# A change to a kernel

A Trainium2 kernel in raw Bass. Each change is traced through the code before it is run; then its result is given, and at the end why.

## The inputs

The reference program's inputs, by name, type and shape:

~~~text
L0_attn_u: float32 [4, 256, 256]
L0_attn_W_in: float32 [256, 1288]
L0_attn_conv_w: float32 [4, 768]
L0_attn_conv_b: float32 [768]
L0_attn_dt_bias: float32 [8]
L0_attn_A_log: float32 [8]
L0_attn_D: float32 [8]
L0_attn_norm_scale: float32 [512]
L0_attn_W_out: float32 [512, 256]
L0_ffn_wg: float32 [8, 256]
L0_ffn_w1: float32 [8, 256, 352]
L0_ffn_w2: float32 [8, 176, 256]
~~~

## The kernel

This version passes the check below. Parts that the changes do not touch are left out, as marked.

~~~python
from contextlib import ExitStack
import numpy as np
import concourse.bass as bass
from concourse import mybir
F32 = mybir.dt.float32
F32R = mybir.dt.float32r
BF16 = mybir.dt.bfloat16
I32 = mybir.dt.int32
U32 = mybir.dt.uint32
ALU = mybir.AluOpType
ACT = mybir.ActivationFunctionType
AX = mybir.AxisListType
P = 128
XG = 6
LEAD = 3
LANE_DVE = 13
YB = 3
BIG = 4096.0
ROUND = 12582912.0
EPS = 1e-5
TOPK_EPS = 1e-20
ATANH = [1.0 / (2 * i + 1) for i in range(8)]
class Chain:
    def __init__(self, sem):
        self.sem, self.n = sem, 0
    def add(self, ins):
        ins.then_inc(self.sem, 1)
        self.n += 1
def build(nc, u_in, w_in, conv_w, conv_b, dt_bias, a_log, d_skip, norm_scale, w_out, wg_t, w1, w2, out):
    T, D = u_in.shape
    NT = T // P
    KD = D // P
    E, _, FF = w1.shape
    F = FF // 2
    FH = F // 2
    DI = w_out.shape[0]
    KI = DI // P
    NHEADS = a_log.shape[1]
    HD = DI // NHEADS
    CONVD = conv_w.shape[1]
    NC = CONVD // P
    TAPS = conv_w.shape[2]
    NPROJ = w_in.shape[1]
    SEQ = 2 * P
    NH = T // 512
    UNITS = 2 * NT + E - 1
    TK = 2 * NT
    EG = 2
    NWG = E // EG
    NW2 = 2
    NWP = NWG // 2
    SEG1, SEG2 = EG * KD * FF, E // NW2 * 2 * D
    ORDER = [KI, KI + 1] + list(range(KI))
    WARM = 7
    DT_AT = 4
    Z_AT = [1, 2, 4, 5, 7, 9, 10, 11]
    xn_dram = nc.dram_tensor("xn_rows", (T, D), F32, kind="Internal").ap()
    y_dram = nc.dram_tensor("y_rows", (2 * T, D), F32, kind="Internal").ap()
    ctx = ExitStack()
    with ctx:
        def sb(name, shape, dt=F32):
            return ctx.enter_context(nc.sbuf_tensor(name, shape, dt))
        def sem(name):
            return ctx.enter_context(nc.semaphore(name))
        W1F, W2F = E * KD * FF, E * 2 * D
        x_sb = sb("x_sb", [P, NT, D])
        w1h = sb("w1h", [P, W1F], F32R)
        w2h = sb("w2h", [FH, W2F], F32R)
        with nc.sbuf_tensor("segl", [P, 2, NHEADS, P], F32R) as segl:
            pass
        winh = sb("winh", [P, KD, NPROJ], F32R)
        wouth = sb("wouth", [P, KI, D], F32R)
        def landing(name, shape):
            with nc.sbuf_tensor(name + "s", shape, F32) as raw:
                pass
            return raw, sb(name + "l", shape, F32R)
        w1s, w1l = landing("w1", [P, W1F])
        w2s, w2l = landing("w2", [FH, W2F])
        with nc.sbuf_tensor("xn_late", [P, NT, D], F32) as xn_late:
            pass
        wins, winl = landing("win", [P, KD, NPROJ])
        wouts, woutl = landing("wout", [P, KI, D])
        ident = sb("ident", [P, P])
        tri = sb("tri", [P, P])
        after = sb("after", [P, P], F32R)
# ... lines 86 to 99 left out
        wsum = sb("wsum", [P, NT])
        wrec = sb("wrec", [P, NT])
        cw = sb("cw", [P, 2, NT])
        tl = sb("tl", [P, E])
        tr = sb("tr", [P, E])
# ... lines 105 to 125 left out
        with nc.sbuf_tensor("xn", [P, NT, D], F32) as xn:
            pass
        segh = sb("segh", [P, 2, NHEADS, P], F32R)
        with ExitStack() as ffn:
            def fb(name, shape, dt=F32):
                return ffn.enter_context(nc.sbuf_tensor(name, shape, dt))
# ... lines 132 to 140 left out
            grec = fb("grec", [P, NT])
            sc = fb("sc", [P, 2, NT])
            top = fb("top", [P, NT, 8])
            topi = fb("topi", [P, NT, 8], U32)
# ... lines 145 to 159 left out
        with nc.sbuf_tensor("xTh", [P, NT, KD, P], F32R) as xTh, nc.sbuf_tensor("xTl", [P, NT, KD, P], F32R) as xTl:
# ... lines 161 to 180 left out
        with nc.sbuf_tensor("dt_rows", [NHEADS, T], F32) as dt_rows:
# ... lines 182 to 187 left out
        with nc.sbuf_tensor("tap2", [P, 2, 512], F32) as tap2:
# ... lines 189 to 194 left out
        bank = [ctx.enter_context(nc.psum_tensor(f"bank{i}", [P, 512], F32)) for i in range(8)]
        ps_turn = [bank[0], bank[1], bank[2]]
        GT = NT // 2
        ps_log = [bank[3 + i][:, 0:GT * E].rearrange("p (t e) -> p t e", t=GT) for i in range(2)]
        ps_rank = bank[6][:, 0:NT * E].rearrange("p (t e) -> p t e", t=NT)
        ps_cnt = bank[7][:, 0:E]
        ps_tab = bank[5][:, 0:3 * UNITS]
        ps_xt = [bank[0][:, 0:D], bank[1][:, 0:D]]
        ps_h = [bank[2][:, 0:FF], bank[3][:, 0:FF]]
        ps_y = [bank[4][:, 0:D], bank[5][:, 0:D]]
        ps_gt = [bank[6][0:FH, 0:2 * P], bank[7][0:FH, 0:2 * P]]
        ps_proj = [bank[3], bank[4]]
        ps_z = [bank[5], bank[6]]
        TH = NT * NHEADS
        ps_dtrow = [bank[7][0:NHEADS, :], bank[2][0:NHEADS, :]]
        ps_dt, ps_cum, ps_end = (bank[7][:, i * TH:(i + 1) * TH] for i in range(3))
        ps_xtok = bank[0]
        ps_btok, ps_cb = bank[1][:, 0:P], bank[1][:, P:2 * P]
        ps_seg = [bank[2], bank[3]]
        ps_ydiag = bank[4]
        ps_yt = bank[5]
        ps_state = ps_yoff = bank[6]
        ps_o = bank[7][:, 0:D]
        ld_x = [sem(f"ld_x{i}") for i in range(2)]
        ld_wg = sem("ld_wg")
        ld_small = sem("ld_small")
        ld_w1 = [sem(f"ld_w1_{i}") for i in range(NWG)]
        ld_w2 = [sem(f"ld_w2_{i}") for i in range(NW2)]
        ld_win = sem("ld_win")
        ld_wout = sem("ld_wout")
        consts = sem("consts")
        w_hi = sem("w_hi")
        w_lo = sem("w_lo")
        w_lo_pool = sem("w_lo_pool")
        wout_scaled = sem("wout_scaled")
        dve_own = sem("dve_own")
# ... lines 231 to 237 left out
        xt_ready = sem("xt_ready")
        xtl_ready = sem("xtl_ready")
        logits_ready = sem("logits_ready")
        gate_in = sem("gate_in")
        gate_exp = sem("gate_exp")
        mask_ready = sem("mask_ready")
        rank_ready = sem("rank_ready")
        units_ready = sem("units_ready")
        lo_ready = sem("lo_ready")
        tab_rows = sem("tab_rows")
        tab_tiles = sem("tab_tiles")
        lane_in = sem("lane_in")
        lane_in_pool = sem("lane_in_pool")
        tab_ready = sem("tab_ready")
        idx_ready = sem("idx_ready")
        rows_ready = sem("rows_ready")
        expert_ready = sem("expert_ready")
        xg_landed = [sem(f"xg_landed{i}") for i in range(XG)]
        uxt_psum = sem("uxt_psum")
        uxh_ready = sem("uxh_ready")
        uxl_ready = sem("uxl_ready")
        h_ready = sem("h_ready")
        sl_ready = sem("sl_ready")
        g_ready = sem("g_ready")
        gt_psum = sem("gt_psum")
        gth_ready = sem("gth_ready")
        gtl_ready = sem("gtl_ready")
        y_psum = sem("y_psum")
        y_ready = sem("y_ready")
        y_stored = [sem(f"y_stored{i}") for i in range(YB)]
        y_back = [sem(f"y_back{i}") for i in range(4)]
        y_scaled = sem("y_scaled")
        x_part = sem("x_part")
        x_done = sem("x_done")
        shift_ready = sem("shift_ready")
        out_stored = sem("out_stored")
        proj_psum = sem("proj_psum")
        tap_ready = sem("tap_ready")
        conv_sum = sem("conv_sum")
        conv_full = sem("conv_full")
        conv_ready = sem("conv_ready")
        z_psum = sem("z_psum")
        z_ready = sem("z_ready")
        dtrow_psum = sem("dtrow_psum")
        dtrow_ready = sem("dtrow_ready")
        dt_psum = sem("dt_psum")
        dt_in = sem("dt_in")
        dt_exp = sem("dt_exp")
        a_exp = sem("a_exp")
        da_ready = sem("da_ready")
        cum_psum = sem("cum_psum")
        cum_exp = sem("cum_exp")
        xtok_psum = sem("xtok_psum")
        cb_psum = sem("cb_psum")
        da_split = sem("da_split")
        seg_in = sem("seg_in")
        seg_low_first = sem("seg_low_first")
        seg_low_in = sem("seg_low_in")
        seg_psum = sem("seg_psum")
        xs_ready = sem("xs_ready")
        btok_ready = sem("btok_ready")
        dec_ready = sem("dec_ready")
        cbm_ready = sem("cbm_ready")
# ... lines 301 to 319 left out
        N_CONST = 11
        N_SMALL = 6
        block = ctx.enter_context(nc.Block())
        @block.sync
        def _(sp):
# ... lines 325 to 334 left out
            w2v = w2.rearrange("e (j p) d -> p e j d", p=FH)
            w2sv = w2s[:, :].rearrange("p (e j d) -> p e j d", e=E, j=2)
            for e in range(E):
                sp.dma_start(w2sv[:, e, :, :], w2v[:, e, :, :]).then_inc(ld_w2[e // (E // NW2)], 16)
            def store_rows(q, src):
                for i in range(NT // 2):
                    sp.wait_ge(xn_ready, NT * q + 2 * i + 2)
                    dst = xn_dram[2 * i * P:2 * (i + 1) * P, :].rearrange("(t p) d -> p t d", p=P)
                    sp.dma_start(dst, src[:, 2 * i:2 * i + 2, :]).then_inc(xn_stored, 16)
# ... lines 344 to 369 left out
        def _(pool):
            own = Chain(pool_own)
            def select(dst, fill, compare, pattern, base, mult):
                pool.affine_select(out=dst, in_=dst, compare_op=compare, fill=fill, base=base,
                                   pattern=pattern, channel_multiplier=mult).then_inc(consts, 1)
# ... lines 375 to 396 left out
            def deviation(q, i):
                n = NT // 2 * q + i
                pool.wait_ge(var_ready, n + 1)
                pool.tensor_tensor(rstd[:, 2 * i:2 * i + 2], vare[:, 2 * i:2 * i + 2], mhalf[:, 0:2], ALU.pow)\
                    .then_inc(rstd_ready, 1)
# ... lines 402 to 411 left out
            def scatter(f, s):
                u = f * UNITS + s
                if s == 0:
                    pool.wait_ge(rows_ready, f + 1)
                pool.wait_ge(y_ready, u + 1)
                pool.indirect_dma_start(y_dram, bass.IndirectOffsetOnAxis(ap=sidx[:, s:s + 1], axis=0),
                                        yo[:, u % YB, :], None, bounds_check=2 * T - 1, oob_is_err=False)\
                    .then_inc(y_stored[u % YB], 16)
            def lanes_of_slots(f):
                pool.wait_ge(lo_ready, f + 1)
                for i in range(LANE_DVE, TK):
                    pool.tensor_scalar(lane_oh[:, i, :], lanes16[:, :], lo[:, i:i + 1], None, ALU.is_equal)\
                        .then_inc(lane_in_pool, 1)
            def moe(f):
                for s in range(XG + LEAD):
                    gather(f, s)
                for s in range(UNITS):
                    scatter(f, s)
                    if s + XG + LEAD < UNITS:
                        gather(f, s + XG + LEAD)
            def low_part(l, s_, h, at, n):
                pool.wait_ge(w_hi, n)
                pool.tensor_tensor(l[:, at], s_[:, at], h[:, at].bitcast(F32), ALU.subtract)\
                    .then_inc(w_lo_pool, 1)
            def seg_input(t):
# ... lines 437 to 444 left out
            def skip_input(t):
                pool.wait_ge(xs_ready, t + 1)
                if t >= 1:
                    pool.wait_ge(yd_used, t)
                pool.tensor_tensor(xd[:, :].rearrange("p (h d) -> p h d", h=NHEADS),
                                   xs[:, :].rearrange("p (h d) -> p h d", h=NHEADS),
                                   dsk[:, :].unsqueeze(2).broadcast_to([P, NHEADS, HD]), ALU.mult)\
                    .then_inc(xd_ready, 1)
# ... lines 453 to 462 left out
            def add_tap(n):
                h, c = divmod(n, NC)
                pool.wait_ge(conv_sum, n + 1)
                dst = conv[:, ORDER[c], 512 * h:512 * (h + 1)].rearrange("p (b s) -> p b s", s=SEQ)[:, :, 1:SEQ]
                src = tap2[:, n % 2, :].rearrange("p (b s) -> p b s", s=SEQ)[:, :, 0:SEQ - 1]
                pool.tensor_tensor(dst, dst, src, ALU.add).then_inc(conv_full, 1)
            def add_first(f, t):
                pool.wait_ge(y_scaled, (NT - 2) * f + t - 1)
                pool.tensor_tensor(x_sb[:, t, :], x_sb[:, t, :], yin[:, 0, t, :], ALU.add).then_inc(x_part, 1)
            def y_deviation(t):
                pool.wait_ge(vy_ready, t + 1)
                pool.tensor_tensor(ry[:, t:t + 1], vy[:, t:t + 1], mhalf[:, 0:1], ALU.pow)\
                    .then_inc(ry_ready, 1)
            pool.wait_ge(consts, N_CONST)
            for i in range(NT // 2):
                deviation(0, i)
            for i in range(NWG - NWP, NWG):
                low_part(w1l, w1s, w1h, slice(i * SEG1, (i + 1) * SEG1), i + 1)
            lanes_of_slots(0)
            moe(0)
            for i in range(NT // 2 + 1):
                if 1 <= i < NT // 2:
# ... lines 485 to 492 left out
            for i in range(NT + 3):
# ... lines 494 to 500 left out
                if 2 <= i < NT + 2:
                    y_deviation(i - 2)
                if i >= 4 and i % 2 == 0:
                    deviation(2, i // 2 - 2)
            lanes_of_slots(1)
            moe(1)
            for t in range(2, NT):
                add_first(1, t)
        @block.scalar
        def _(act):
            def turned(q, i):
                act.wait_ge(xt_psum, NT // 2 * q + i + 1)
                dst = (xTh if q == 1 else xT)[:, 2 * i:2 * i + 2, :, :].rearrange("p t k n -> p (t k n)")
                act.activation(dst, ps_turn[i % 3][:, :], ACT.Copy).then_inc(xt_ready, 1)
            def gate(f, i):
                act.wait_ge(gate_in, 2 * f + i + 1)
                at = slice(i * GT, (i + 1) * GT)
                act.activation(ge[:, at, :], gl[:, at, :], ACT.Exp).then_inc(gate_exp, 1)
            def slot_values(f):
                act.wait_ge(units_ready, f + 1)
                act.activation(tab[:, 0, :, :], unit_oh[:, :, :], ACT.Copy, scale=prow[:, 0:1])\
                   .then_inc(tab_rows, 1)
                for c in range(2):
                    at = slice(c * NT, (c + 1) * NT)
                    act.activation(tab[:, 2, at, :], unit_oh[:, at, :], ACT.Copy, scale=float(c * T) - BIG)\
                       .then_inc(tab_rows, 1)
            def high_part(dst, src, ready=None, count=16):
                if ready is not None:
                    act.wait_ge(ready, count)
                act.activation(dst, src, ACT.Copy).then_inc(w_hi, 1)
            def unit_x(f, s):
                u = f * UNITS + s
                act.wait_ge(uxt_psum, u + 1)
                if u >= 2:
                    act.wait_ge(h_ready, u - 1)
                act.activation(uxh[:, u % 2, :, :].rearrange("p k n -> p (k n)"), ps_xt[u % 2], ACT.Copy)\
                    .then_inc(uxh_ready, 1)
            def unit_silu(f, s):
                u = f * UNITS + s
                act.wait_ge(h_ready, u + 1)
                if u >= 2:
                    act.wait_ge(g_ready, u - 1)
                act.activation(sl[:, u % 2, :], ps_h[u % 2][:, 0:F], ACT.Silu).then_inc(sl_ready, 1)
            def unit_g(f, s):
                u = f * UNITS + s
                act.wait_ge(gt_psum, u + 1)
                if u >= 2:
                    act.wait_ge(y_psum, u - 1)
                act.activation(gth[:, u % 2, :, :].rearrange("p k n -> p (k n)"), ps_gt[u % 2], ACT.Copy)\
                    .then_inc(gth_ready, 1)
            def moe(f):
                act.activation(table_call[:, :], mhalf[:, 0:1], ACT.Silu).then_inc(act_own, 1)
                act.wait_ge(act_own, f + 1)
                unit_x(f, 0)
                unit_x(f, 1)
                for s in range(UNITS + 1):
                    if s < UNITS:
                        unit_silu(f, s)
                    if s + 2 < UNITS:
                        unit_x(f, s + 2)
                    if s >= 1:
                        unit_g(f, s - 1)
                    if f == 0 and 4 <= s < 4 + 2 * KD:
                        k, part = divmod(s - 4, 2)
                        at = slice(part * NPROJ // 2, (part + 1) * NPROJ // 2)
                        high_part(winh[:, k, at], wins[:, k, at], ld_win)
                    if f == 0 and 10 <= s < 10 + KI:
                        high_part(wouth[:, s - 10, :], wouts[:, s - 10, :], wout_scaled, s - 9)
            act.wait_ge(consts, N_CONST)
            early = [(w1h[:, i * SEG1:(i + 1) * SEG1], w1s[:, i * SEG1:(i + 1) * SEG1], ld_w1[i], 16 * EG)
                     for i in range(NWG)]
            early += [(w2h[:, i * SEG2:(i + 1) * SEG2], w2s[:, i * SEG2:(i + 1) * SEG2], ld_w2[i],
                       16 * (E // NW2)) for i in range(NW2)]
            turned(0, 0)
            turned(0, 1)
            high_part(*early[0])
            high_part(*early[1])
            turned(0, 2)
            turned(0, 3)
            gate(0, 0)
            high_part(*early[2])
            gate(0, 1)
            for e in early[3:5]:
                high_part(*e)
            slot_values(0)
            for e in early[5:]:
                high_part(*e)
            moe(0)
            def scale_first(f, t):
                act.wait_ge(y_back[t // 2], 32 * (f + 1))
                act.activation(yin[:, 0, t, :], yin[:, 0, t, :], ACT.Copy, scale=cw[:, 0, t:t + 1])\
                   .then_inc(y_scaled, 1)
            def normalise(i):
                act.wait_ge(shift_ready, i + 1)
                for t in (2 * i, 2 * i + 1):
                    act.activation(xn[:, t, :], x_sb[:, t, :], ACT.Identity, bias=shift[:, t:t + 1],
                                   scale=rstd[:, t:t + 1]).then_inc(xn_ready, 1)
            for t in range(2, NT):
                scale_first(0, t)
            for i in range(NT // 2 + 1):
                if i < NT // 2:
                    normalise(i)
                if i >= 1:
                    turned(1, i - 1)
            def tap(n):
                h, c = divmod(n, NC)
                act.wait_ge(proj_psum, n + 1)
                act.activation(conv[:, ORDER[c], 512 * h:512 * (h + 1)], ps_proj[n % 2][:, :], ACT.Copy,
                               scale=cwt[:, ORDER[c], TAPS - 1:TAPS])
                if n >= 2:
                    act.wait_ge(conv_full, n - 1)
                act.activation(tap2[:, n % 2, :], ps_proj[n % 2][:, :], ACT.Copy,
                               scale=cwt[:, ORDER[c], TAPS - 2:TAPS - 1]).then_inc(tap_ready, 1)
            def conv_silu(n):
                h, c = divmod(n, NC)
                act.wait_ge(conv_full, n + 1)
                part = conv[:, ORDER[c], 512 * h:512 * (h + 1)]
                act.activation(part, part, ACT.Silu, bias=cbt[:, ORDER[c]:ORDER[c] + 1]).then_inc(conv_ready, 1)
            def z_silu(t):
                act.wait_ge(z_psum, t + 1)
                act.activation(sz[:, t, :], ps_z[t % 2][:, :], ACT.Silu).then_inc(z_ready, 1)
# ... lines 622 to 631 left out
            def decays(t):
                hh = NHEADS // 2
                for i in range(2):
                    act.wait_ge(seg_psum, 2 * t + i + 1)
                    if t >= 1:
                        act.wait_ge(mm_ready, t)
                    act.activation(dec[:, i * hh:(i + 1) * hh, :].rearrange("p h l -> p (h l)"),
                                   ps_seg[i][:, :], ACT.Exp).then_inc(dec_ready, 1)
            def copy_state(t):
                act.wait_ge(state_psum, t // 2 + 1)
                if t >= 2:
                    act.wait_ge(yoff_psum, t // 2)
                act.activation(state[:, :], ps_state[:, :], ACT.Copy).then_inc(state_ready, 1)
            def squares(t):
                act.wait_ge(yg_ready, t + 1)
                if t >= 1:
                    act.wait_ge(ssq_ready, t)
                act.activation(ysq[:, :], yg[:, t % 2, :], ACT.Square, accum_out=ssq[:, t:t + 1])\
                    .then_inc(ssq_ready, 1)
            def seg_low(t):
                act.wait_ge(seg_psum, 2 * (t - 1))
                for h in range(NHEADS):
                    last = act.activation(segl[:, t % 2, h, :], tri[:, :], ACT.Copy, scale=dal[:, t, h:h + 1])
                last.then_inc(seg_low_in, 1)
            def y_high(t):
                act.wait_ge(yt_psum, t + 1)
                if t >= 1:
                    act.wait_ge(o_psum, t)
                act.activation(yth[:, :, :].rearrange("p k n -> p (k n)"), ps_yt[:, :], ACT.Copy)\
                    .then_inc(yth_ready, 1)
# ... lines 662 to 700 left out
            slot_values(1)
            moe(1)
            for t in range(2, NT):
                scale_first(1, t)
        @block.tensor
        def _(pe):
            def turn(q, i):
                n = NT // 2 * q
                src = xn_late if q == 2 else xn
                pe.wait_ge(xn_ready, NT * q + 2 * i + 2)
                if i >= 3:
                    pe.wait_ge(xt_ready, n + i - 2)
                    if q == 1:
                        pe.wait_ge(xtl_ready, i - 2)
                for j in range(2):
                    for k in range(KD):
                        last = pe.transpose(ps_turn[i % 3][:, (j * KD + k) * P:(j * KD + k + 1) * P],
                                            src[:, 2 * i + j, k * P:(k + 1) * P], ident[:, :])
                last.then_inc(xt_psum, 1)
            def split3(out_ap, pairs):
                n = len(pairs)
                for a in range(3):
                    for i, (lh, ll, rh, rl) in enumerate(pairs):
                        l, r = ((lh, rh), (lh, rl), (ll, rh))[a]
                        last = pe.matmul(out_ap, l, r, start=(a == 0 and i == 0), stop=(a == 2 and i == n - 1))
                return last
            def logits(f, i):
                pe.wait_ge(xt_ready, NT // 2 * 2 * f + i + 1)
                for t in (2 * i, 2 * i + 1):
                    for k in range(KD):
                        last = pe.matmul(ps_log[t // GT][:, t % GT, :], xT[:, t, k, :], wgt[:, k, :],
                                         start=(k == 0), stop=(k == KD - 1))
                last.then_inc(logits_ready, 1)
            def keep_warm(count, free):
                for _ in range(count):
                    pe.matmul(free[:, :], ones16[:, :], ones16[:, 0:1].broadcast_to([P, 512]), start=True, stop=True)
            def route(f):
                pe.wait_ge(mask_ready, 2 * f + 2)
                pe.matmul(ps_rank, before16[:, :], m16[:, NT - 1:2 * NT - 1, :], start=True, stop=False)
                for d in range(1, NT):
                    last = pe.matmul(ps_rank, ones16[:, :], m16[:, NT - 1 - d:2 * NT - 1 - d, :],
                                     start=False, stop=(d == NT - 1))
                for t in range(NT):
                    last = pe.matmul(ps_cnt, ones16[:, :], m16[:, NT - 1 + t, :], start=(t == 0),
                                     stop=(t == NT - 1))
                last.then_inc(rank_ready, 1)
                keep_warm(WARM + 2, bank[4])
                pe.wait_ge(tab_tiles, f + 1)
                pe.wait_ge(tab_rows, 3 * (f + 1))
                for i in range(TK):
                    if i < LANE_DVE:
                        pe.wait_ge(lane_in, LANE_DVE * f + i + 1)
                    else:
                        pe.wait_ge(lane_in_pool, (TK - LANE_DVE) * f + i - LANE_DVE + 1)
                    last = pe.matmul(ps_tab.rearrange("p (a u) -> p a u", a=3), lane_oh[:, i, :], tab[:, :, i, :],
                                     start=(i == 0), stop=(i == TK - 1))
                last.then_inc(tab_ready, 1)
            def unit_turn_x(f, s):
                u = f * UNITS + s
                pe.wait_ge(xg_landed[u % XG], 16 * (u // XG + 1))
                if u >= 2:
                    pe.wait_ge(uxl_ready, u - 1)
                for k in range(KD):
                    last = pe.transpose(ps_xt[u % 2][:, k * P:(k + 1) * P], xg[:, u % XG, k * P:(k + 1) * P],
                                        ident[:, :])
                last.then_inc(uxt_psum, 1)
            def unit_up(f, s, e):
                u = f * UNITS + s
                pe.wait_ge(uxl_ready, u + 1)
                if u >= 2:
                    pe.wait_ge(g_ready, u - 1)
                b = u % 2
                pairs = []
                for k in range(KD):
                    at = e * (KD * FF) + k * FF
                    pairs.append((uxh[:, b, k, :], uxl[:, b, k, :],
                                  w1h[:, bass.ds(at, FF)], w1l[:, bass.ds(at, FF)]))
                split3(ps_h[b], pairs).then_inc(h_ready, 1)
            def unit_turn_g(f, s):
                u = f * UNITS + s
                pe.wait_ge(g_ready, u + 1)
                if u >= 2:
                    pe.wait_ge(gtl_ready, u - 1)
                for j in range(2):
                    last = pe.transpose(ps_gt[u % 2][:, j * P:(j + 1) * P], g[:, u % 2, j * FH:(j + 1) * FH],
                                        ident[:, :])
                last.then_inc(gt_psum, 1)
            def unit_down(f, s, e):
                u = f * UNITS + s
                pe.wait_ge(gtl_ready, u + 1)
                if u >= 2:
                    pe.wait_ge(y_ready, u - 1)
                b = u % 2
                pairs = []
                for j in range(2):
                    at = e * (2 * D) + j * D
                    pairs.append((gth[:, b, j, :], gtl[:, b, j, :],
                                  w2h[:, bass.ds(at, D)], w2l[:, bass.ds(at, D)]))
                split3(ps_y[b], pairs).then_inc(y_psum, 1)
            def moe(f):
                keep_warm(2 * WARM - 1, bank[4])
                pe.wait_ge(expert_ready, f + 1)
                expert = {0: pe.value_load(ue[0:1, 0:1], min_val=0, max_val=E - 1)}
                unit_turn_x(f, 0)
                unit_turn_x(f, 1)
                if f == 0:
                    pe.wait_ge(w_hi, NWG + NW2)
                    pe.wait_ge(w_lo, NWG - NWP + NW2)
                    pe.wait_ge(w_lo_pool, NWP)
                for s in range(UNITS + 2):
                    if s < UNITS:
                        unit_up(f, s, expert[s])
                    if s + 1 < UNITS:
                        expert[s + 1] = pe.value_load(ue[0:1, s + 1:s + 2], min_val=0, max_val=E - 1)
                    if s + 2 < UNITS:
                        unit_turn_x(f, s + 2)
                    if 1 <= s <= UNITS:
                        unit_turn_g(f, s - 1)
                    if s >= 2:
                        unit_down(f, s - 2, expert.pop(s - 2))
            pe.wait_ge(consts, N_CONST)
            keep_warm(WARM + 1, bank[4])
            pe.wait_ge(ld_wg, 16)
            turn(0, 0)
            keep_warm(WARM // 2, bank[4])
            turn(0, 1)
            logits(0, 0)
            logits(0, 1)
            turn(0, 2)
            turn(0, 3)
            logits(0, 2)
            logits(0, 3)
            route(0)
            moe(0)
            def project(n):
                h, c = divmod(n, NC)
                pe.wait_ge(xtl_ready, 2 * h + 2)
                if n >= 2:
                    pe.wait_ge(conv_sum, n - 1)
                col = DI + ORDER[c] * P
                pairs = [(winh[:, k, col:col + P], winl[:, k, col:col + P],
                          xTh[:, 4 * h:4 * h + 4, k, :], xTl[:, 4 * h:4 * h + 4, k, :]) for k in range(KD)]
                split3(ps_proj[n % 2][:, :].rearrange("p (t n) -> p t n", t=4), pairs).then_inc(proj_psum, 1)
            def project_dt(h):
                pe.wait_ge(xtl_ready, 2 * h + 2)
                pairs = [(winh[:, k, DI + CONVD:NPROJ], winl[:, k, DI + CONVD:NPROJ],
                          xTh[:, 4 * h:4 * h + 4, k, :], xTl[:, 4 * h:4 * h + 4, k, :]) for k in range(KD)]
                split3(ps_dtrow[h].rearrange("p (t n) -> p t n", t=4), pairs).then_inc(dtrow_psum, 1)
            def turn_dt():
                pe.wait_ge(dtrow_ready, 2)
                for t in range(NT):
                    last = pe.transpose(ps_dt[:, t * NHEADS:(t + 1) * NHEADS], dt_rows[:, t * P:(t + 1) * P],
                                        ident[0:NHEADS, 0:NHEADS])
                last.then_inc(dt_psum, 1)
            def project_z(t):
                if t >= 2:
                    pe.wait_ge(z_ready, t - 1)
                pairs = [(xTh[:, t, k, :], xTl[:, t, k, :], winh[:, k, 0:DI], winl[:, k, 0:DI])
                         for k in range(KD)]
                split3(ps_z[t % 2][:, :], pairs).then_inc(z_psum, 1)
            pe.wait_ge(w_hi, NWG + NW2 + 2 * KD + KI)
            pe.wait_ge(w_lo, NWG - NWP + NW2 + 2 * KD + KI)
            turn(1, 0)
            turn(1, 1)
            keep_warm(WARM, bank[5])
            turn(1, 2)
            project_dt(0)
# ... lines 868 to 882 left out
            def by_token(t):
                tok = slice(t * P, (t + 1) * P)
                pe.wait_ge(conv_ready, NC * (t // 4 + 1))
                if t >= 1:
# ... lines 887 to 912 left out
            def carry(t):
                tok = slice(t * P, (t + 1) * P)
                if t % 2 == 0:
                    pe.wait_ge(xde_ready, t // 2 + 1)
# ... lines 917 to 946 left out
            def project_out(t):
                pe.wait_ge(ytl_ready, t + 1)
                if t >= 1:
                    pe.wait_ge(o_used, t)
                else:
                    pe.wait_ge(cum_exp, 2)
                pairs = [(yth[:, k, :], ytl[:, k, :], wouth[:, k, :], woutl[:, k, :]) for k in range(KI)]
                split3(ps_o, pairs).then_inc(o_psum, 1)
            for i in range(NT + 3):
# ... lines 956 to 969 left out
                if i == NT:
                    turn(2, 0)
                    turn(2, 1)
                    keep_warm(WARM - 1, bank[2])
            turn(2, 2)
            logits(1, 2)
            turn(2, 3)
            logits(1, NT // 2 - 1)
            route(1)
            moe(1)
        @block.vector
        def _(dve):
            own = Chain(dve_own)
            def settle():
                dve.wait_ge(dve_own, own.n)
# ... lines 985 to 993 left out
            def normalise(q, i):
                dst = xn_late if q == 2 else xn
                dve.wait_ge(rstd_ready, NT // 2 * q + i + 1)
                for t in (2 * i, 2 * i + 1):
                    dve.tensor_scalar(dst[:, t, :], x_sb[:, t, :], mv[:, t, 0:1], rstd[:, t:t + 1],
                                      ALU.subtract, ALU.mult).then_inc(xn_ready, 1)
            def gate(f, i):
                def over_e(a):
                    return a.unsqueeze(2).broadcast_to([P, GT, E])
                at = slice(i * GT, (i + 1) * GT)
                dve.wait_ge(logits_ready, NT // 2 * f + GT // 2 * (i + 1))
                own.add(dve.tensor_reduce(lmax[:, at], ps_log[i], AX.X, ALU.max))
                settle()
                dve.tensor_tensor(gl[:, at, :], ps_log[i], over_e(lmax[:, at]), ALU.subtract).then_inc(gate_in, 1)
                dve.wait_ge(gate_exp, 2 * f + i + 1)
                for t in range(i * GT, (i + 1) * GT):
                    own.add(dve.max(top[:, t, :], ge[:, t, :]))
                settle()
                for t in range(i * GT, (i + 1) * GT):
                    own.add(dve.max_index(topi[:, t, :], top[:, t, :], ge[:, t, :]))
                settle()
                ohv = oh[:, :, :].rearrange("p (c t) e -> p c t e", c=2)
                for c in range(2):
                    own.add(dve.tensor_tensor(ohv[:, c, at, :], over_e(topi[:, at, c]),
                                              lanes[:, 0:E].unsqueeze(1).broadcast_to([P, GT, E]), ALU.is_equal))
                if i == 0:
                    own.add(dve.memset(m16[:, 0:NT - 1, :], 0.0))
                settle()
                dve.tensor_tensor(m16[:, NT - 1 + i * GT:NT - 1 + (i + 1) * GT, :], ohv[:, 0, at, :],
                                  ohv[:, 1, at, :], ALU.add).then_inc(mask_ready, 1)
            def weights(f):
                own.add(dve.tensor_reduce(gsum[:, :], ge[:, :, :], AX.X, ALU.add))
                settle()
                own.add(dve.reciprocal(grec[:, :], gsum[:, :]))
                settle()
                for c in range(2):
                    own.add(dve.tensor_tensor(sc[:, c, :], top[:, :, c], grec[:, :], ALU.mult))
                settle()
                own.add(dve.tensor_tensor(wsum[:, :], sc[:, 0, :], sc[:, 1, :], ALU.add))
                settle()
                own.add(dve.tensor_scalar(wsum[:, :], wsum[:, :], TOPK_EPS, None, ALU.add))
                settle()
                own.add(dve.reciprocal(wrec[:, :], wsum[:, :]))
                settle()
                for c in range(2):
                    own.add(dve.scalar_tensor_tensor(out=cw[:, c, :], in0=sc[:, c, :], scalar=0.5, in1=wrec[:, :],
                                                     op0=ALU.mult, op1=ALU.mult))
            def route(f):
                dve.wait_ge(rank_ready, f + 1)
                own.add(dve.tensor_scalar(tr[:, :], ps_cnt, (P - 1) / 2.0, 1.0 / P, ALU.add, ALU.mult))
                settle()
                own.add(dve.tensor_scalar(tl[:, :], tr[:, :], ROUND, -ROUND, ALU.add, ALU.add))
                settle()
                own.add(dve.tensor_tensor_scan(incl[:, :], tl[:, :], zer[:, :], 0.0, ALU.add, ALU.add))
                settle()
                own.add(dve.tensor_tensor(base[:, :], incl[:, :], tl[:, :], ALU.subtract))
                settle()
                own.add(dve.scalar_tensor_tensor(out=slot[:, :, :],
                                                 in0=base[:, :].unsqueeze(1).broadcast_to([P, NT, E]),
                                                 scalar=float(P), in1=ps_rank, op0=ALU.mult, op1=ALU.add))
                settle()
                own.add(dve.tensor_tensor(osl[:, :, :].rearrange("p (c t) e -> p c (t e)", c=2),
                                          oh[:, :, :].rearrange("p (c t) e -> p c (t e)", c=2),
                                          slot[:, :, :].rearrange("p t e -> p (t e)").unsqueeze(1)
                                          .broadcast_to([P, 2, NT * E]), ALU.mult))
                settle()
                own.add(dve.tensor_reduce(slk[:, :], osl[:, :, :], AX.X, ALU.add))
                settle()
                own.add(dve.tensor_scalar(hif[:, :], slk[:, :], -(P - 1) / 2.0, 1.0 / P, ALU.add, ALU.mult))
                settle()
                own.add(dve.tensor_scalar(hi[:, :], hif[:, :], ROUND, -ROUND, ALU.add, ALU.add))
                settle()
                dve.scalar_tensor_tensor(out=lo[:, :], in0=hi[:, :], scalar=-float(P), in1=slk[:, :],
                                         op0=ALU.mult, op1=ALU.add).then_inc(lo_ready, 1)
                dve.tensor_tensor(unit_oh[:, :, :], hi[:, :].unsqueeze(2).broadcast_to([P, TK, UNITS]),
                                  lanes[:, :].unsqueeze(1).broadcast_to([P, TK, UNITS]), ALU.is_equal)\
                   .then_inc(units_ready, 1)
                dve.wait_ge(units_ready, f + 1)
                dve.tensor_tensor(tab[:, 1, :, :], unit_oh[:, :, :],
                                  tile_id[:, :].unsqueeze(2).broadcast_to([P, TK, UNITS]), ALU.mult)\
                   .then_inc(tab_tiles, 1)
                dve.wait_ge(lo_ready, f + 1)
                for i in range(LANE_DVE):
                    dve.tensor_scalar(lane_oh[:, i, :], lanes16[:, :], lo[:, i:i + 1], None, ALU.is_equal)\
                       .then_inc(lane_in, 1)
                dve.wait_ge(tab_ready, f + 1)
                own.add(dve.tensor_copy(srow[:, :], ps_tab[:, 0:UNITS]))
                settle()
                dve.scalar_tensor_tensor(out=gidx[:, :], in0=ps_tab[:, UNITS:2 * UNITS], scalar=float(P),
                                         in1=srow[:, :], op0=ALU.mult, op1=ALU.add).then_inc(idx_ready, 1)
                dve.wait_ge(idx_ready, f + 1)
                own.add(dve.tensor_scalar(srow[:, :], gidx[:, :], BIG, None, ALU.add))
                settle()
                dve.tensor_tensor(sidx[:, :], srow[:, :], ps_tab[:, 2 * UNITS:3 * UNITS], ALU.add)\
                   .then_inc(rows_ready, 1)
                own.add(dve.tensor_tensor(ule[:, :, :], incl[:, :].unsqueeze(1).broadcast_to([P, UNITS, E]),
                                          lanes[:, :].unsqueeze(2).broadcast_to([P, UNITS, E]), ALU.is_le))
                settle()
                own.add(dve.tensor_reduce(uef[:, :], ule[:, :, :], AX.X, ALU.add))
                settle()
                dve.tensor_scalar(ue[:, :], uef[:, :], float(E - 1), None, ALU.min).then_inc(expert_ready, 1)
            def unit_x(f, s):
                u = f * UNITS + s
                dve.wait_ge(uxh_ready, u + 1)
                if u >= 2:
                    dve.wait_ge(h_ready, u - 1)
                dve.tensor_tensor(uxl[:, u % 2, :, :].rearrange("p k n -> p (k n)"), ps_xt[u % 2],
                                  uxh[:, u % 2, :, :].rearrange("p k n -> p (k n)").bitcast(F32),
                                  ALU.subtract).then_inc(uxl_ready, 1)
            def unit_gate(f, s):
                u = f * UNITS + s
                dve.wait_ge(sl_ready, u + 1)
                if u >= 2:
                    dve.wait_ge(gt_psum, u - 1)
                dve.tensor_tensor(g[:, u % 2, :], ps_h[u % 2][:, F:FF], sl[:, u % 2, :], ALU.mult)\
                   .then_inc(g_ready, 1)
            def unit_g(f, s):
                u = f * UNITS + s
                dve.wait_ge(gth_ready, u + 1)
                if u >= 2:
                    dve.wait_ge(y_psum, u - 1)
                dve.tensor_tensor(gtl[:, u % 2, :, :].rearrange("p k n -> p (k n)"), ps_gt[u % 2],
                                  gth[:, u % 2, :, :].rearrange("p k n -> p (k n)").bitcast(F32),
                                  ALU.subtract).then_inc(gtl_ready, 1)
            def unit_y(f, s):
                u = f * UNITS + s
                dve.wait_ge(y_psum, u + 1)
                if u >= YB:
                    dve.wait_ge(y_stored[u % YB], 16 * (u // YB))
                dve.tensor_copy(yo[:, u % YB, :], ps_y[u % 2]).then_inc(y_ready, 1)
            def moe(f):
                unit_x(f, 0)
                unit_x(f, 1)
                for s in range(UNITS + 2):
                    if s < UNITS:
                        unit_gate(f, s)
                    if s + 2 < UNITS:
                        unit_x(f, s + 2)
                    if 1 <= s <= UNITS:
                        unit_g(f, s - 1)
                    if s >= 2:
                        unit_y(f, s - 2)
                    if f == 0 and 5 <= s < 5 + 2 * KD:
                        k, part = divmod(s - 5, 2)
                        at = slice(part * NPROJ // 2, (part + 1) * NPROJ // 2)
                        dve.wait_ge(w_hi, NWG + NW2 + s - 4)
                        dve.tensor_tensor(winl[:, k, at], wins[:, k, at], winh[:, k, at].bitcast(F32),
                                          ALU.subtract).then_inc(w_lo, 1)
                    if f == 0 and s == 9:
                        dve.wait_ge(ld_wout, 16)
                        dve.wait_ge(ld_small, 16 * N_SMALL)
                        for k in range(KI):
                            dve.tensor_scalar(wouts[:, k, :], wouts[:, k, :], nsc[:, k:k + 1], None, ALU.mult)\
                               .then_inc(wout_scaled, 1)
                    if f == 0 and 11 <= s < 11 + KI:
                        k = s - 11
                        dve.wait_ge(w_hi, NWG + NW2 + 2 * KD + k + 1)
                        dve.tensor_tensor(woutl[:, k, :], wouts[:, k, :], wouth[:, k, :].bitcast(F32),
                                          ALU.subtract).then_inc(w_lo, 1)
            def combine(f, i):
                dve.wait_ge(y_back[i], 32 * (f + 1))
                for t in (2 * i, 2 * i + 1):
                    if i == 0:
                        own.add(dve.scalar_tensor_tensor(out=x_sb[:, t, :], in0=yin[:, 0, t, :],
                                                         scalar=cw[:, 0, t:t + 1], in1=x_sb[:, t, :],
                                                         op0=ALU.mult, op1=ALU.add))
                if i == 0:
                    settle()
                for t in (2 * i, 2 * i + 1):
                    if i >= 1:
                        dve.wait_ge(x_part, (NT - 2) * f + t - 1)
                    dve.scalar_tensor_tensor(out=x_sb[:, t, :], in0=yin[:, 1, t, :], scalar=cw[:, 1, t:t + 1],
                                             in1=x_sb[:, t, :], op0=ALU.mult, op1=ALU.add).then_inc(x_done, 1)
            def mean_shift(i):
                dve.wait_ge(rstd_ready, NT // 2 + i + 1)
                at = slice(2 * i, 2 * i + 2)
                dve.scalar_tensor_tensor(out=shift[:, at], in0=mv[:, at, 0], scalar=-1.0, in1=rstd[:, at],
                                         op0=ALU.mult, op1=ALU.mult).then_inc(shift_ready, 1)
            def turned_low(i):
                dve.wait_ge(xt_ready, NT // 2 + i + 1)
                dve.tensor_tensor(xTl[:, 2 * i:2 * i + 2, :, :].rearrange("p t k n -> p (t k n)"),
                                  ps_turn[i % 3][:, :],
                                  xTh[:, 2 * i:2 * i + 2, :, :].rearrange("p t k n -> p (t k n)").bitcast(F32),
                                  ALU.subtract).then_inc(xtl_ready, 1)
            def low_part(i):
                dve.wait_ge(w_hi, i + 1)
                at = slice(i * SEG1, (i + 1) * SEG1)
                dve.tensor_tensor(w1l[:, at], w1s[:, at], w1h[:, at].bitcast(F32), ALU.subtract).then_inc(w_lo, 1)
            dve.wait_ge(consts, N_CONST)
            for i in range(NT // 2 + 1):
                if i < NT // 2:
                    if i % (NT // 4) == 0:
                        dve.wait_ge(ld_x[i // (NT // 4)], 16)
                    statistics(0, i)
                if i >= 1:
                    normalise(0, i - 1)
            low_part(0)
            gate(0, 0)
            low_part(1)
            gate(0, 1)
            route(0)
            for i in range(NW2):
                dve.wait_ge(w_hi, NWG + i + 1)
                at = slice(i * SEG2, (i + 1) * SEG2)
                dve.tensor_tensor(w2l[:, at], w2s[:, at], w2h[:, at].bitcast(F32), ALU.subtract).then_inc(w_lo, 1)
            weights(0)
            moe(0)
            for i in range(NT // 2 + 1):
                if i < NT // 2:
                    combine(0, i)
                if i >= 1:
                    mean_shift(i - 1)
                if i < NT // 2:
                    dve.wait_ge(x_done, 2 * i + 2)
                    statistics(1, i)
                if i >= 2:
                    turned_low(i - 2)
            v = [P, NT, NHEADS]
            def flat(a):
                return a[:, :, :].rearrange("p t h -> p (t h)")
            def dt_steps():
                made = 0
                def chained(ins):
                    nonlocal made
                    own.add(ins)
                    made = own.n
                def previous():
                    dve.wait_ge(dve_own, made)
                dve.wait_ge(dt_psum, 1)
                chained(dve.tensor_tensor(dtx[:, :, :], ps_dt.rearrange("p (t h) -> p t h", t=NT),
                                          dtb[:, :].unsqueeze(1).broadcast_to(v), ALU.add))
                yield
                previous()
                dve.scalar_tensor_tensor(out=dta[:, :, :], in0=dtx[:, :, :], scalar=-1.0, in1=dtx[:, :, :],
                                         op0=ALU.mult, op1=ALU.min).then_inc(dt_in, 1)
                yield
                yield
                yield
# ... lines 1232 to 1270 left out
                previous()
                dve.tensor_tensor(dal[:, :, :], da[:, :, :], dah[:, :, :].bitcast(F32), ALU.subtract)\
                   .then_inc(da_split, 1)
            spans = 512 // SEQ
# ... lines 1275 to 1308 left out
            def heads(a):
                return a.rearrange("p (h d) -> p h d", h=NHEADS)
# ... lines 1311 to 1352 left out
            def y_variance(t):
                dve.wait_ge(ssq_ready, t + 1)
                dve.tensor_scalar(vy[:, t:t + 1], ssq[:, t:t + 1], 1.0 / DI, EPS, ALU.mult, ALU.add)\
                   .then_inc(vy_ready, 1)
            def y_low(t):
                dve.wait_ge(yth_ready, t + 1)
                if t >= 1:
                    dve.wait_ge(o_psum, t)
                dve.tensor_tensor(ytl[:, :, :].rearrange("p k n -> p (k n)"), ps_yt[:, :],
                                  yth[:, :, :].rearrange("p k n -> p (k n)").bitcast(F32), ALU.subtract)\
                   .then_inc(ytl_ready, 1)
            def add_mixed(t):
                dve.wait_ge(o_psum, t + 1)
                dve.wait_ge(ry_ready, t + 1)
                dve.scalar_tensor_tensor(out=x_sb[:, t, :], in0=ps_o, scalar=ry[:, t:t + 1],
                                         in1=x_sb[:, t, :], op0=ALU.mult, op1=ALU.add).then_inc(o_used, 1)
            for i in range(NT + 3):
                if i < NT:
                    scale_dt(i)
                    mix_matrix(i)
                if 1 <= i < NT + 1:
                    gated(i - 1)
                if 2 <= i < NT + 2:
                    y_variance(i - 2)
                if i >= 3:
                    add_mixed(i - 3)
                if 2 <= i < NT + 2:
                    y_low(i - 2)
                if i >= 4 and i % 2 == 0:
                    dve.wait_ge(o_used, i - 2)
                    statistics(2, i // 2 - 2)
                if i >= 5 and i % 2 == 1:
                    normalise(2, (i - 5) // 2)
                if i == NT + 1:
                    gate(1, 0)
            normalise(2, NT // 2 - 1)
            gate(1, 1)
            route(1)
            weights(1)
            moe(1)
            for i in range(NT // 2):
                combine(1, i)
def kernel(**inputs):
    import concourse.bacc as bacc
    from concourse.bass_utils import run_bass_kernel_spmd
    get = {k: np.asarray(v) for k, v in inputs.items()}
    u = get["L0_attn_u"]
    conv_w = get["L0_attn_conv_w"]
    row = lambda a: np.ascontiguousarray(a.reshape(1, -1))
    cols = lambda a: np.ascontiguousarray(a.reshape(-1, P).T)
    arrays = {
        "u": np.ascontiguousarray(u.reshape(-1, u.shape[-1])),
        "w_in": np.ascontiguousarray(get["L0_attn_W_in"]),
        "conv_w": np.ascontiguousarray(conv_w.T[None]),
        "conv_b": cols(get["L0_attn_conv_b"]),
        "dt_bias": row(get["L0_attn_dt_bias"]),
        "a_log": row(get["L0_attn_A_log"]),
        "d_skip": row(get["L0_attn_D"]),
        "norm_scale": cols(get["L0_attn_norm_scale"]),
        "w_out": np.ascontiguousarray(get["L0_attn_W_out"]),
        "wg_t": np.ascontiguousarray(get["L0_ffn_wg"].T),
        "w1": np.ascontiguousarray(get["L0_ffn_w1"]),
        "w2": np.ascontiguousarray(get["L0_ffn_w2"]),
    }
    nc = bacc.Bacc("TRN2", target_bir_lowering=False, num_devices=1)
    args = [nc.dram_tensor(n, a.shape, mybir.dt.from_np(a.dtype), kind="ExternalInput").ap()
            for n, a in arrays.items()]
    out = nc.dram_tensor("out", arrays["u"].shape, F32, kind="ExternalOutput").ap()
    build(nc, *args, out)
    r = run_bass_kernel_spmd(nc, [arrays], core_ids=[0])
    return r.results[0]["out"].reshape(u.shape)
~~~

## The check

Each version is built for the chip and then run in the instruction-level simulator with its race detector on. The run must end, and the outputs must be finite and agree with the reference within bounds. A version can fail by a data race, a semaphore race, a deadlock, NaN or inf, wrong values, a read of memory that it has not written, or a refusal by the build. The simulator fills memory that was never written with NaN and refuses most reads of bytes that still belong to an earlier tile. The race detector takes semaphore waits and drains, with what follows from them, as order. Queue order serves between TensorE's matmuls and transposes, except in the row-tile case below; on another engine it does not order a compute instruction's write after an earlier compute instruction's read, whatever the distance. It also counts as data races, when nothing orders them, two engines on one PSUM bank and 32-partition quadrant, reads included; two matmuls from different row tiles of one tiling mode into one bank and quadrant; and two Pool instructions in which different Q7 cores both read or both write the same 16 partitions, the cores being counted from each operand's start partition. A wait on an engine's compute instruction covers its earlier compute instructions. Most reads of SBUF or PSUM bytes last written under another tensor's name are refused, padding included.

## Change 1, to the kernel above

~~~diff
--- before.py
+++ after.py
@@ -48,7 +48,7 @@
     EG = 2
     NWG = E // EG
     NW2 = 2
-    NWP = NWG // 2
+    NWP = NWG - 1
     SEG1, SEG2 = EG * KD * FF, E // NW2 * 2 * D
     ORDER = [KI, KI + 1] + list(range(KI))
     WARM = 7
@@ -266,6 +266,7 @@
         y_ready = sem("y_ready")
         y_stored = [sem(f"y_stored{i}") for i in range(YB)]
         y_back = [sem(f"y_back{i}") for i in range(4)]
+        cw_ready = sem("cw_ready")
         y_scaled = sem("y_scaled")
         x_part = sem("x_part")
         x_done = sem("x_done")
@@ -587,6 +588,8 @@
                 high_part(*e)
             moe(0)
             def scale_first(f, t):
+                if t == 2:
+                    act.wait_ge(cw_ready, 2 * (f + 1))
                 act.wait_ge(y_back[t // 2], 32 * (f + 1))
                 act.activation(yin[:, 0, t, :], yin[:, 0, t, :], ACT.Copy, scale=cw[:, 0, t:t + 1])\
                    .then_inc(y_scaled, 1)
@@ -804,8 +807,8 @@
                 unit_turn_x(f, 0)
                 unit_turn_x(f, 1)
                 if f == 0:
-                    pe.wait_ge(w_hi, NWG + NW2)
-                    pe.wait_ge(w_lo, NWG - NWP + NW2)
+                    pe.wait_ge(w_hi, NWG)
+                    pe.wait_ge(w_lo, NWG - NWP)
                     pe.wait_ge(w_lo_pool, NWP)
                 for s in range(UNITS + 2):
                     if s < UNITS:
@@ -816,6 +819,9 @@
                         unit_turn_x(f, s + 2)
                     if 1 <= s <= UNITS:
                         unit_turn_g(f, s - 1)
+                    if f == 0 and s == 2:
+                        pe.wait_ge(w_hi, NWG + NW2)
+                        pe.wait_ge(w_lo, NWG - NWP + NW2)
                     if s >= 2:
                         unit_down(f, s - 2, expert.pop(s - 2))
             pe.wait_ge(consts, N_CONST)
@@ -828,6 +834,7 @@
             logits(0, 1)
             turn(0, 2)
             turn(0, 3)
+            keep_warm(WARM // 2 + 1, bank[5])
             logits(0, 2)
             logits(0, 3)
             route(0)
@@ -1036,8 +1043,8 @@
                 own.add(dve.reciprocal(wrec[:, :], wsum[:, :]))
                 settle()
                 for c in range(2):
-                    own.add(dve.scalar_tensor_tensor(out=cw[:, c, :], in0=sc[:, c, :], scalar=0.5, in1=wrec[:, :],
-                                                     op0=ALU.mult, op1=ALU.mult))
+                    dve.scalar_tensor_tensor(out=cw[:, c, :], in0=sc[:, c, :], scalar=0.5, in1=wrec[:, :],
+                                             op0=ALU.mult, op1=ALU.mult).then_inc(cw_ready, 1)
             def route(f):
                 dve.wait_ge(rank_ready, f + 1)
                 own.add(dve.tensor_scalar(tr[:, :], ps_cnt, (P - 1) / 2.0, 1.0 / P, ALU.add, ALU.mult))
@@ -1124,6 +1131,8 @@
             def moe(f):
                 unit_x(f, 0)
                 unit_x(f, 1)
+                if f == 0:
+                    low_part_2(1)
                 for s in range(UNITS + 2):
                     if s < UNITS:
                         unit_gate(f, s)
@@ -1151,6 +1160,8 @@
                         dve.tensor_tensor(woutl[:, k, :], wouts[:, k, :], wouth[:, k, :].bitcast(F32),
                                           ALU.subtract).then_inc(w_lo, 1)
             def combine(f, i):
+                if i == 0:
+                    dve.wait_ge(cw_ready, 2 * (f + 1))
                 dve.wait_ge(y_back[i], 32 * (f + 1))
                 for t in (2 * i, 2 * i + 1):
                     if i == 0:
@@ -1179,6 +1190,10 @@
                 dve.wait_ge(w_hi, i + 1)
                 at = slice(i * SEG1, (i + 1) * SEG1)
                 dve.tensor_tensor(w1l[:, at], w1s[:, at], w1h[:, at].bitcast(F32), ALU.subtract).then_inc(w_lo, 1)
+            def low_part_2(i):
+                dve.wait_ge(w_hi, NWG + i + 1)
+                at = slice(i * SEG2, (i + 1) * SEG2)
+                dve.tensor_tensor(w2l[:, at], w2s[:, at], w2h[:, at].bitcast(F32), ALU.subtract).then_inc(w_lo, 1)
             dve.wait_ge(consts, N_CONST)
             for i in range(NT // 2 + 1):
                 if i < NT // 2:
@@ -1189,15 +1204,11 @@
                     normalise(0, i - 1)
             low_part(0)
             gate(0, 0)
-            low_part(1)
             gate(0, 1)
             route(0)
-            for i in range(NW2):
-                dve.wait_ge(w_hi, NWG + i + 1)
-                at = slice(i * SEG2, (i + 1) * SEG2)
-                dve.tensor_tensor(w2l[:, at], w2s[:, at], w2h[:, at].bitcast(F32), ALU.subtract).then_inc(w_lo, 1)
+            low_part_2(0)
+            moe(0)
             weights(0)
-            moe(0)
             for i in range(NT // 2 + 1):
                 if i < NT // 2:
                     combine(0, i)
@@ -1388,8 +1399,8 @@
             normalise(2, NT // 2 - 1)
             gate(1, 1)
             route(1)
+            moe(1)
             weights(1)
-            moe(1)
             for i in range(NT // 2):
                 combine(1, i)
 def kernel(**inputs):
~~~

### Trace

1. Hunks in order.
 - `NWP = NWG - 1`: moves the split of the `w1l` segments between Pool and DVE.
 - `cw_ready = sem(...)`: one new semaphore.
 - ACT `scale_first`: waits `cw_ready >= 2*(f+1)` at t == 2.
 - PE `moe`: weaker `w_hi`/`w_lo` waits at entry, with the full ones at s == 2 before `unit_down`.
 - PE: `keep_warm(WARM // 2 + 1, bank[5])` after `turn(0, 3)`.
 - `weights`: both `cw` writes increment `cw_ready` instead of `dve_own`.
 - DVE `moe`: `low_part_2(1)` after the first two `unit_x`.
 - `combine`: waits `cw_ready` at i == 0.
 - New helper `low_part_2`; `low_part(1)` and the w2 loop are removed; `low_part_2(0)` comes before `moe(0)`.
 - `weights(f)` now follows `moe(f)` for both f.

2. Sizes. `turn` puts 2·KD·128 columns in a 512-column bank, so KD = 2 and D = 256. Four `y_back` semaphores give NT = 8. The old DVE program issued two `low_part` calls and waited for `NWG - NWP`; with NWG = 4 that is 2, so E = 8 and UNITS = 23. The new NWP is 3. DVE makes segment 0, and Pool's `range(NWG - NWP, NWG)` is 1, 2, 3. Together they cover 0..3 once each.

3. Do Pool's segments read finished data? For i = 1, `pool.wait_ge(w_hi, n)` has n = 2, and `high_part(*early[1])` is the second `w_hi` increment. For i = 3, n = 4, which is `early[3]`. The landing buffer `w1s` and `w1l` share bytes; each instruction reads and writes the same slice elementwise, and neighbouring slices stay untouched, so no later segment meets bytes renamed too early. All operands are SBUF and start at partition 0, so each Q7 core keeps to its own partitions. The operand kinds are those Pool already had.

4. Could Pool stall the front end by waiting for w_hi = 4? ACT emits `early[3]` after `gate(0, 1)`, which needs `gate_in` 2, hence logits, turns, `xn_ready`, and `rstd_ready` from Pool. All four `deviation(0, i)` calls precede the `low_part` loop, so nothing in that chain depends on the waiting Pool instruction. `lanes_of_slots(0)` follows. PE `route(0)` waits for it, while ACT reaches `early[3]` before any such wait. No cycle.

5. The `w_lo` counts. DVE increments are `low_part(0)` = 1, `low_part_2(0)` = 2, `low_part_2(1)` = 3, then 2·KD + KI in `moe(0)`. The entry wait is `NWG - NWP` = 1 with `w_lo_pool` 3 and `w_hi` 4: all of w1h and w1l. `unit_up` at s = 0, 1, 2 reads only w1h/w1l. The first `unit_down` is at s = 2, behind `w_hi >= 6` and `w_lo >= 3`: all of w2h and w2l, whichever expert is loaded. The later wait `NWG - NWP + NW2 + 2*KD + KI` equals 3 + 2·KD + KI, exactly the total. One engine produces each of `w_lo` and `w_lo_pool`, so no other increment fills a count.

6. Can PE at s == 2 deadlock? DVE's `low_part_2(1)` sits after `unit_x(0, 0)` and `unit_x(0, 1)`, which wait `uxh_ready` 1 and 2. ACT makes those from `uxt_psum`, and PE issued both turns before entering the loop. `w_hi` = 6 comes from `early[5]`, before ACT `moe(0)`. `low_part_2(0)` needs `w_hi` 5, which is `early[4]`, before `slot_values(0)`. Everything needed is ahead of PE's wait.

7. The waits lost with `low_part(1)` and the w2 loop are `w_hi >= 2`, 5 and 6 on DVE. `gate(0, 1)` has its own `logits_ready` and `gate_exp` waits and no access to w1. The w2 waits return with their instructions. The `winl` step at s = 5 waits `w_hi >= NWG + NW2 + 1` = 7, as before.

8. Does the new `keep_warm` on bank 5 collide? It writes four times into `bank[5][:, :]` with start and stop set, reading `ones16`, already used after `consts`. Bank 5's first later use is `ps_tab`, written by PE with `start=(i == 0)`; DVE reads it only after `tab_ready`. Before that point, printed ACT and DVE code reads banks 0 to 4 only. All matmuls there span 128 rows, so no second row tile exists. The PSUM rules of the Trainium skill have start clear the bank's bits, so the junk does not accumulate.

9. `cw` producers and consumers. `weights(0)` makes `cw_ready` 2, `weights(1)` makes 4. Readers: `combine(f, 0)` waits 2 then 4, and later combines follow on the same DVE queue behind that wait; `scale_first(f, 2)` waits the same, covering t = 3..7. No printed reader uses the old `dve_own` count. `Chain.n` drops with its increments, so each `settle()` still equals the real total.

10. Write after read on `cw` between passes: ACT reads in `scale_first(0, t)` raise `y_scaled`; Pool's `add_first` waits it and raises `x_part`; DVE waits `x_part` 6 in `combine(0, 3)`. DVE's own first-pass reads are followed by many waits on DVE. `sc` and `wrec`, read by the uncounted `cw` instructions, are covered by DVE's `cw_ready` wait before `weights(1)` writes them.

11. Do `top`, `ge`, `sc` and `grec` survive until the later `weights`? The visible `top`, `sc`, `grec` are in the `ffn` stack, whose bytes `xTh`/`xTl` reuse. ACT writes `xTh` in `turned(1, 0)`, after `scale_first(0, 2)` waited `cw_ready` 2, and that covers every earlier read in `weights(0)`. DVE writes `xTl` after its own wait. `xn` is 2048 words, as is `segh` with NHEADS = 8 from the 512-column `ps_seg`, so `xn` ends where `ffn` starts and does not reach those buffers. Printed `moe` instructions write `uxh`, `uxl`, `sl`, `g`, `gth`, `gtl`, `yo`, none of these names. For f = 1, `gate(1, ·)` rewrites `top` and `ge`, and only `route` and `moe` come between.

12. Placement of `ge`, `gsum`, `yin` and the rest of the `ffn` list is left out, as is `fetch_rows`; whether `yin` shares bytes with gate buffers cannot be read, and no printed line shows it.

13. Waits that went with `weights` before `moe`: its settles came after route's last uncounted reads. PE writes bank 5 in `unit_down` behind `expert_ready`, issued on DVE after the `sidx` read of `ps_tab`; that wait covers it. Banks 6 and 7 (`ps_rank`, `ps_cnt`) are likewise read earlier than `expert_ready`. Moe's DVE outputs have their own waits.

14. Cycle check for `cw_ready`: DVE reaches `weights` once `moe` ends. ACT waits only after its own `moe`, and PE and Pool do not wait on it inside `moe`. One extra semaphore is added.

15. Weighing: the riskiest access is the late read of `top`/`sc` in recycled `ffn` bytes, closed by `act.wait_ge(cw_ready, 2 * (f + 1))` ahead of `turned(1, 0)`; next is w2l at the first `unit_down`, closed by `pe.wait_ge(w_lo, NWG - NWP + NW2)`. No fault was found; the unseen layout leaves a little doubt. The forecast is a pass.

Verdict before the run: it passes the check (chance of passing: 86 in 100).

### Result

The version passed the check.

## Why change 1 passed

A near version failed with a data race:

~~~text
RaceCondition: Single-core race (core 0)
READ(cw) without proper synchronization with prior op WRITE(cw) which is DVE instruction #202, but this READ is only synchronized with DVE instructions through #201.
Prior Instruction I-5769 : DVE TensorScalarPtr wait:S[dve_own]>=59 out=[dt.float32@cw_set:[[16, 128], [1, 8]]] in=[dt.float32@sc_set:[[16, 128], [1, 8]], 0.5, dt.float32@wrec_set:[[8, 128], [1, 8]]] op0=AluOpType.mult reverse0=False op1=AluOpType.mult reverse1=False apply_transpose=False is_tensor_scalar_addr=False is_scalar_tensor_tensor=True is_tensor_tensor_scan=False negate_second_output=False  update:S[dve_own]++1
[cut]
~~~

From that version to this one:

~~~diff
--- before.py
+++ after.py
@@ -267,4 +267,5 @@
         y_stored = [sem(f"y_stored{i}") for i in range(YB)]
         y_back = [sem(f"y_back{i}") for i in range(4)]
+        cw_ready = sem("cw_ready")
         y_scaled = sem("y_scaled")
         x_part = sem("x_part")
@@ -588,4 +589,6 @@
             moe(0)
             def scale_first(f, t):
+                if t == 2:
+                    act.wait_ge(cw_ready, 2 * (f + 1))
                 act.wait_ge(y_back[t // 2], 32 * (f + 1))
                 act.activation(yin[:, 0, t, :], yin[:, 0, t, :], ACT.Copy, scale=cw[:, 0, t:t + 1])\
@@ -1041,6 +1044,6 @@
                 settle()
                 for c in range(2):
-                    own.add(dve.scalar_tensor_tensor(out=cw[:, c, :], in0=sc[:, c, :], scalar=0.5, in1=wrec[:, :],
-                                                     op0=ALU.mult, op1=ALU.mult))
+                    dve.scalar_tensor_tensor(out=cw[:, c, :], in0=sc[:, c, :], scalar=0.5, in1=wrec[:, :],
+                                             op0=ALU.mult, op1=ALU.mult).then_inc(cw_ready, 1)
             def route(f):
                 dve.wait_ge(rank_ready, f + 1)
@@ -1158,4 +1161,6 @@
                                           ALU.subtract).then_inc(w_lo, 1)
             def combine(f, i):
+                if i == 0:
+                    dve.wait_ge(cw_ready, 2 * (f + 1))
                 dve.wait_ge(y_back[i], 32 * (f + 1))
                 for t in (2 * i, 2 * i + 1):
~~~

The riskiest place is `cw`. Both calls of `weights(f)` now follow `moe(f)`, so its writes stand directly before their readers. DVE's `combine(f, 0)` and ACT's `scale_first(f, 2)` wait `y_back`; on the printed lines its rows come from `unit_y`, before `weights`, so that wait does not cover the `cw` writes.

The near version counted those writes on `dve_own`, and nothing waited for that count before the reads. Its message blames the write with `wait:S[dve_own]>=59`, likely `cw[:, 0, :]`, the first after the last `settle()`. A reader synchronized through #201, likely the `wrec` reciprocal, is likely DVE's own `combine(0, 0)`; the message does not name it. ACT's read looks equally bare, but was not the one identified.

Here both writes do `.then_inc(cw_ready, 1)`, and both readers wait `cw_ready` at `2 * (f + 1)`: 2, then 4. In the kernel before the change, `weights` preceded `moe`, whose later DVE increments and waits covered the writes.

The deciding rule is the checker's: a read needs a wait covering the write, and on the same engine too a wait or an explicit drain. The Trainium skill agrees for VectorE: its DRAIN does not make a same-engine read-after-write safe.

On a chip. No chip run of this version is shown, and a pass in the simulator leaves that open.

The trace in hindsight. The forecast was right. Step 9 decided it: `cw_ready` reaches 2 and 4, and both reading engines wait for it. Step 15 nevertheless ranks `top`/`sc` as riskiest, while the near run broke at `cw`.

Step 8 is false: "reads banks 0 to 4 only". Before `tab_ready`, DVE's `route` also reads `ps_cnt` in bank 7 and `ps_rank` in bank 6; bank 5 stays unread, so its conclusion stands. Step 2 names the wrong engine: the old DVE program only raised `w_lo`, and the wait for `NWG - NWP + NW2` stood on PE; its sizes stand. Step 11's list of what the printed `moe` writes is short: in the first pass the engines also write, among others, `winh`, `winl`, `wouts`, `wouth`, `woutl` and `w2l`, none of them a gate buffer. Step 11 is false for `gate(1, 0)`: "only `route` and `moe` come between". `add_mixed`, `statistics`, `normalise` and `gate(1, 1)` also come between.

Step 11's byte sharing was partly inferred, and step 12 left the hidden `ffn` layout and `fetch_rows` open. The pass settles both for the simulator.

To carry over. When a small computation is moved behind a long phase, list every reader of its result, the producing engine included, and check that each wait still covers the write in its new place.
